# A change to a kernel

A Trainium2 kernel in raw Bass. Each change is traced through the code before it is run; then its result is given, and at the end why.

## The inputs

From the reference program:

~~~python
kernel_name = 'mk_conv_attn_hybrid_d2_conv_nchw256_r4_12e807'
~~~

The reference program's inputs, by name, type and shape:

~~~text
x: float32 [4, 64, 16, 16]
L0_conv_w1: float32 [16, 64]
L0_conv_gamma: float32 [16]
L0_conv_beta: float32 [16]
L0_conv_mean: float32 [16]
L0_conv_var: float32 [16]
L0_conv_w2: float32 [196, 16]
L0_conv_b2: float32 [196]
L0_conv_wp: float32 [64, 64]
L1_attn_Wq: float32 [64, 512]
L1_attn_Wk: float32 [64, 512]
L1_attn_Wv: float32 [64, 512]
L1_attn_Wo: float32 [512, 64]
L1_ffn_Wr: float32 [64, 8]
L1_ffn_br: float32 [8]
L1_ffn_W1: float32 [8, 64, 128]
L1_ffn_b1: float32 [8, 128]
L1_ffn_W2: float32 [8, 128, 64]
L1_ffn_b2: float32 [8, 64]
L1_ffn_gamma: float32 [64]
L1_ffn_beta: float32 [64]
~~~

## The kernel

This version passes the check below. Parts that the changes do not touch are left out, as marked.

~~~python
from contextlib import ExitStack
import concourse.bass as bass
from concourse import mybir
F32 = mybir.dt.float32
BF16 = mybir.dt.bfloat16
I32 = mybir.dt.int32
U32 = mybir.dt.uint32
ALU = mybir.AluOpType
ACT = mybir.ActivationFunctionType
AX = mybir.AxisListType
P = 128
B, C, H, W = 4, 64, 16, 16
HW = H * W
BH = B // 2
TOK = P
NS = HW // TOK
NT = BH * NS * 2
NQ = BH * NS
K = 7
PAD = K // 2
GC = 16
G = C // GC
CR = C // 4
HP = H // 2
WINR = K + 1
TAP0 = 2 * W - 1
TAPS = TAP0 + P + 1
EDGES = [*range(PAD), *range(W - PAD, W)]
PARTS = [(1, 1), (1, 2), (1, 3), (2, 1), (2, 2), (3, 1)]
BIAS0 = CR * len(PARTS)
HEADS = 8
EXP = 8
FF = 128
TOPK = 2
CAPACITY = -(-B * HW * 5 // (4 * EXP))
EPS = 1e-5
BANK = 512
NBANK = 8
C_ID, C_REP, C_PAIR, C_BLK, C_MASK = 0, P, 2 * P, 3 * P, 4 * P
C_GROUP = C_MASK + 4
C_MEAN = C_GROUP + 2 * G
C_END = C_MEAN + 1
HV = 5
VPART, GPART = slice(0, HV), slice(HV, HEADS)
WARM = {"start": 7, "group": 4, "taps": 4, "bands": 6, "half": 1, "products": 2, "norm1": 2, "gk": 3, "scores": 3,
        "softmax": 2, "softmax_end": 4, "z": 3, "m": 4, "output": 2, "norm2": 2, "routing": 3, "second": 1, "norm3": 0}
CHUNKS = [
    ("gn", "V"), ("w1T", "V"), ("w2T", "A"), ("wrep", "V"), ("y0", "A"), ("bn", "V"), ("y1", "A"),
    ("x0", "A"), ("x1", "A"), ("x2", "A"), ("x3", "A"),
    ("wpT", "A"),
    ("w0", "V"), ("w1", "A"), ("w2", "V"), ("w3", "A"), ("w4", "V"), ("w5", "A"), ("w6", "V"), ("w7", "A"),
    ("d0", "V"), ("d1", "A"), ("d2", "V"), ("d3", "A"),
    ("t0", "A"), ("t1", "A"), ("t2", "A"), ("t3", "A"),
    ("wvT", "A"), ("b1T", "A"),
    ("gram", "V"), ("eT", "A"), ("gk0", "V"), ("gk1", "A"), ("gks", "V"), ("attn0", "A"), ("attn1", "A"), ("astat", "V"),
    ("o0", "O"), ("o1", "O"), ("o2", "O"), ("o3", "O"), ("z0", "V"), ("z1", "A"), ("m", "V"),
    ("t2T", "A"), ("fT", "A"), ("fsum", "V"), ("logits", "V"),
    ("h0", "A"), ("h1", "A"), ("h2", "A"), ("h3", "A"), ("h4", "A"), ("h5", "A"),
    ("h6", "A"), ("h7", "A"), ("ffn0", "V"), ("ffn1", "V"), ("ffn2", "V"), ("ffn3", "V"), ("nT0", "V"), ("nT1", "V"),
]
INDEX = {name: j for j, (name, _) in enumerate(CHUNKS)}
FIRST = [(t, k, l) for t in range(BH) for k in range(TOPK) for l in range(2)]
def reads_until(j):
    return sum(1 for _, r in CHUNKS[:j + 1] if r == CHUNKS[j][1])
def build(nc, d, out):
    with ExitStack() as ctx:
        def sb(name, shape, dt=F32):
            return ctx.enter_context(nc.sbuf_tensor(name, shape, dt))
        def sem(name):
            return ctx.enter_context(nc.semaphore(name))
        consts = sb("consts", [P, C_END])
        ident = consts[:, C_ID:C_ID + P]
# ... lines 73 to 81 left out
        w1 = sb("w1", [CR, C])
# ... lines 83 to 86 left out
        w2T = sb("w2T", [CR + 1, G * K * K])
# ... lines 88 to 98 left out
        wo = sb("wo", [P, HEADS, C])
# ... lines 100 to 116 left out
        w1T = sb("w1T", [P, P])
        taps = sb("taps", [P, G, 1 + len(EDGES), TAPS], BF16)
# ... lines 119 to 130 left out
        gram = sb("gram", [P, BH, P])
        gk = sb("gk", [P, BH, HEADS, C])
        a = sb("a", [P, HEADS, BH, C])
        ac = sb("ac", [P, HEADS, BH, C])
        asq = sb("asq", [P, HEADS, BH, C])
        amax = sb("amax", [P, HEADS, BH])
        ast = sb("ast", [P, 2, HEADS, BH])
        asc = sb("asc", [P, 2, HEADS, BH])
        wqs = sb("wqs", [P, HEADS])
        wks = sb("wks", [P, HEADS])
        ar = sb("ar", [P, HEADS, BH])
        prob = sb("prob", [P, HEADS, BH, C])
        rsum = sb("rsum", [P, HEADS, BH])
        wos = sb("wos", [P, HEADS, BH, C])
# ... lines 145 to 147 left out
        t2T = sb("t2T", [P, BH, HW])
        f = sb("f", [P, NT, C])
        fT = sb("fT", [P, BH, HW])
# ... lines 151 to 166 left out
        ps = ctx.enter_context(nc.psum_tensor("ps", [P, NBANK, BANK], F32))
        def bank(name):
            return ps[:, INDEX[name] % NBANK, :]
        written = sem("psum_written")
        read_v = sem("psum_read_by_vector")
        read_a = sem("psum_read_by_scalar")
        read_o = sem("psum_output_read_by_scalar")
        v_seq = sem("vector_steps")
        dma = {k: sem("loaded_" + k) for k in ("const", "x", "w1", "bn", "w2", "wp", "wq", "wk", "wv", "wo", "wr", "w_ffn", "fb1", "fb2", "gb", "br")}
        stored = sem("stored")
        const = {k: sem("made_" + k) for k in ("wq", "wr", "taps", "gram", "m", "xp", "wpg", "ones", "eps", "zeros")}
        made = {k: sem("sb_" + k) for k in (
            "w2c", "taps", "bns", "bnab", "bn_var", "bn_std", "gmv", "g_var", "g_std", "xn", "yc",
            "wks", "wqs", "qk", "c", "cr", "ast", "a_var", "a_std", "asq", "a", "amax", "prob", "rr", "wos_g", "wos_v", "ar",
            "rl", "logit", "exp1", "logit2", "exp2", "dtop", "etop", "pick", "picked", "w1s", "w2s", "b2s", "fb", "res", "gate",
            "e", "f", "n", "f_g", "n_g", "e_rs", "f_rs", "n_rs", "f_nb", "n_nb", "attn_out", "u", "e_var", "e_std", "f_var", "f_std", "n_var", "n_std")}
        block = ctx.enter_context(nc.Block())
        def tap_view(g, v, lo, hi):
            at = TAP0 - PAD
            return taps[:, g, v, at:at + K * W].rearrange("p (i j) -> p i j", j=W)[:, :, lo:hi]
        def wait_chunk(eng, name):
            eng.wait_ge(written, INDEX[name] + 1)
        def wait_read(eng, name):
            j = INDEX[name]
            eng.wait_ge({"V": read_v, "A": read_a, "O": read_o}[CHUNKS[j][1]], reads_until(j))
        def involution_reads(eng, copy, names, read):
            for name in names:
                wait_chunk(eng, name)
                src = bank(name)
                if name == "wpT":
                    copy(wpT[:, :], src[:, 0:C]).then_inc(read, 1)
                    continue
                i = int(name[1:])
                if name[0] == "x":
                    t_, q = divmod(4 * i, HP)
                    copy(xw[:, t_, q:q + 4, :], src).then_inc(read, 1)
                elif name[0] == "w":
                    g, w0 = i % G, 8 * (i // G)
                    copy(wt[:, :, :, :, :, g, w0:w0 + 8].rearrange("p l t q r w -> p (l t q) r w"),
                         src.rearrange("p (w r q) -> p q r w", w=8, r=2)).then_inc(read, 1)
                else:
                    t_, s = divmod(i, NS)
                    copy(dsb[:, :, t_, 8 * s:8 * s + 8, :].rearrange("p g h w -> p h g w"),
                         src.rearrange("p (h g w) -> p h g w", h=8, g=G)).then_inc(read, 1)
        def edge_taps(copy, v, done):
            w = EDGES[v - 1]
            lo, hi = max(0, PAD - w), min(K, W + PAD - w)
            at = TAP0 - PAD
            dst = taps[:, :, v, at:at + K * W].rearrange("p g (i j) -> p g i j", j=W)[:, :, :, lo:hi]
            copy(dst, w2c[:, :, :, lo:hi]).then_inc(done, 1)
        @block.sync
        def _(sp):
            sp.dma_start(x[:, :, :], d["x"].rearrange("(t u) c h w -> (u c) t (h w)", t=BH)).then_inc(dma["x"], 16)
            for i, name in enumerate(("gamma", "beta", "mean", "var")):
                sp.dma_start(bnv[:, i:i + 1], d["L0_conv_" + name].rearrange("(c o) -> c o", o=1)).then_inc(dma["bn"], 16)
            sp.dma_start(w2l[:, :, 0:CR], d["L0_conv_w2"].rearrange("(g k) c -> k g c", g=G)).then_inc(dma["w2"], 16)
            sp.dma_start(w2l[:, :, CR:CR + 1], d["L0_conv_b2"].rearrange("(g k o) -> k g o", g=G, o=1), allow_slow_non_contiguous=True).then_inc(dma["w2"], 16)
# ... lines 224 to 244 left out
        def _(pool):
            def zero(ap, name):
                return pool.memset(ap, 0.0).then_inc(const[name], 1)
# ... lines 248 to 260 left out
                edge_taps(pool.tensor_copy, v, made["taps"])
# ... lines 262 to 267 left out
            def wide(v):
                return v.unsqueeze(3).to_broadcast([P, HEADS - HV, BH, C])
            pool.wait_ge(made["amax"], 2)
            pool.tensor_tensor(ac[:, GPART, :, :], a[:, GPART, :, :], wide(amax[:, GPART, :]), ALU.subtract).then_inc(made["c"], 1)
            pool.wait_ge(made["c"], 1)
            pool.wait_ge(made["ar"], 1)
            pool.tensor_tensor(ac[:, GPART, :, :], ac[:, GPART, :, :], wide(ar[:, GPART, :]), ALU.mult).then_inc(made["cr"], 1)
            pool.wait_ge(made["rr"], 2)
            pool.wait_ge(dma["wo"], 32)
            pool.tensor_tensor(wos[:, GPART, :, :], wo[:, GPART, :].unsqueeze(2).to_broadcast([P, HEADS - HV, BH, C]),
                               wide(rsum[:, GPART, :]), ALU.mult).then_inc(made["wos_g"], 1)
            pool.wait_ge(made["f"], NQ)
            pool.wait_ge(made["f_g"], NQ)
            for i in range(BH):
                pool.wait_ge(made["b2s"], i + 1)
                pool.tensor_tensor(fb[:, 4 * i:4 * i + 4, :].rearrange("p (s l) c -> p s (l c)", s=NS), f[:, 4 * i:4 * i + 4, :].rearrange("p (s l) c -> p s (l c)", s=NS),
                                   b2s[:, 2 * i:2 * i + 2, :].rearrange("p l c -> p (l c)").unsqueeze(1).to_broadcast([P, NS, P]), ALU.add).then_inc(made["fb"], 1)
        @block.scalar
        def _(act):
            act.dma_start(consts[:, :], d["consts"]).then_inc(dma["const"], 16)
            act.dma_start(w1[:, :], d["L0_conv_w1"]).then_inc(dma["w1"], 16)
            act.preload_act_table(ACT.Sqrt)
            def copy(dst, src):
                return act.activation(dst, src, ACT.Copy)
            def root(k, i):
                _, mv, sd, _ = norms[k]
                act.wait_ge(made[k + "_var"], i + 1)
                act.activation(sd[:, 2 * i:2 * i + 2], mv[:, 2 * i:2 * i + 2, 1], ACT.Sqrt, bias=eps[:, :]).then_inc(made[k + "_std"], 1)
            def apply(k, dst, src, i):
                _, _, sd, nb = norms[k]
                j = 2 * i + 1
                act.wait_ge(made[k + "_nb"], i + 1)
                act.activation(dst[:, j, :], src[:, j, :], ACT.Identity, scale=sd[:, j:j + 1], bias=nb[:, i:i + 1]).then_inc(made[k + "_g"], 1)
            def read_input(i):
                wait_chunk(act, f"t{i}")
                copy(t[:, 2 * i:2 * i + 2, :], bank(f"t{i}")[:, 0:P]).then_inc(read_a, 1)
            def read_output(i):
                act.wait_ge(made["attn_out"], i + 1)
                copy(t2[:, 2 * i:2 * i + 2, :], bank(f"o{i}")[:, 0:P]).then_inc(read_o, 1)
            act.wait_ge(const["eps"], 1)
            act.wait_ge(dma["bn"], 64)
            act.activation(bn_t[:, 0:1], bnv[:, 3:4], ACT.Sqrt, bias=eps[0:CR, :]).then_inc(made["bn_std"], 1)
            act.wait_ge(made["g_var"], 1)
            act.activation(gr[:, :], gd[:, :], ACT.Sqrt, bias=eps[:, :]).then_inc(made["g_std"], 1)
            wait_chunk(act, "w2T")
            copy(w2T[:, :], bank("w2T")[0:CR + 1, 0:G * K * K]).then_inc(read_a, 1)
            act.wait_ge(made["bns"], 1)
            for l in range(2):
                wait_chunk(act, f"y{l}")
                src = bank(f"y{l}").rearrange("p (q r w) -> p q r w", r=2, w=W)
                act.activation(yf[:, :, :, l, :].rearrange("p w r q -> p q r w"), src, ACT.Relu,
                               bias=bns[:, 1:2], scale=bns[:, 0:1]).then_inc(read_a, 1)
            act.wait_ge(made["w2c"], 1)
            act.wait_ge(const["taps"], 2)
            for v in (3, 4):
                edge_taps(copy, v, made["taps"])
            involution_reads(act, copy, [c for c, r in CHUNKS[INDEX["x0"]:INDEX["d3"] + 1] if r == "A"], read_a)
            for i in range(NQ):
                read_input(i)
                root("e", i)
            wait_chunk(act, "wvT")
            copy(wvT[:, :, :], bank("wvT")[:, 0:HEADS // 2 * C]).then_inc(read_a, 1)
            wait_chunk(act, "b1T")
            copy(fb1T[:, :], bank("b1T")[:, 0:EXP]).then_inc(read_a, 1)
            wait_chunk(act, "eT")
            copy(eT[:, :, :], bank("eT")).then_inc(read_a, 1)
            wait_chunk(act, "gk1")
            copy(gk[:, 1, :, :], bank("gk1")).then_inc(read_a, 1)
            for i in range(2):
                hs = slice(i * HEADS // 2, (i + 1) * HEADS // 2)
                wait_chunk(act, f"attn{i}")
                act.activation(asq[:, hs, :, :], bank(f"attn{i}"), ACT.Square).then_inc(made["asq"], 1)
            for i in range(2):
                hs = slice(i * HEADS // 2, (i + 1) * HEADS // 2)
                copy(a[:, hs, :, :], bank(f"attn{i}")).then_inc(read_a, 1)
            act.wait_ge(made["a_var"], 1)
            act.activation(ar[:, :, :], asc[:, 1, :, :], ACT.Sqrt, bias=eps[:, :]).then_inc(made["a_std"], 1)
            act.preload_act_table(ACT.Exp)
            act.wait_ge(made["ast"], 1)
            act.activation(prob[:, VPART, :, :], ac[:, VPART, :, :], ACT.Exp).then_inc(made["prob"], 1)
            act.wait_ge(made["cr"], 1)
            act.activation(prob[:, GPART, :, :], ac[:, GPART, :, :], ACT.Exp).then_inc(made["prob"], 1)
            act.preload_act_table(ACT.Sqrt)
            wait_chunk(act, "z1")
            copy(z[:, 1, :, :, :], bank("z1")).then_inc(read_a, 1)
            for i in range(NQ):
                read_output(i)
            root("f", 0)
            root("f", 1)
            apply("f", f, t2, 0)
            root("f", 2)
            apply("f", f, t2, 1)
            root("f", 3)
            apply("f", f, t2, 2)
            apply("f", f, t2, 3)
            act.preload_act_table(ACT.Exp)
            act.wait_ge(dma["gb"], 64)
            wait_chunk(act, "t2T")
            act.activation(t2T[:, :, :], bank("t2T"), ACT.Identity, bias=gb[:, 1:2]).then_inc(read_a, 1)
            wait_chunk(act, "fT")
            copy(fT[:, :, :], bank("fT")).then_inc(read_a, 1)
            act.wait_ge(made["logit"], 1)
            act.activation(rt[:, 1, :, :], rt[:, 0, :, :], ACT.Exp).then_inc(made["exp1"], 1)
            act.wait_ge(made["logit2"], 1)
            act.activation(rt[:, 1, :, :], rt[:, 0, :, :], ACT.Exp).then_inc(made["exp2"], 1)
            act.wait_ge(made["dtop"], 1)
            act.activation(gate[:, :, 1:2], rs[:, 4, 0:B].unsqueeze(2), ACT.Exp).then_inc(made["etop"], 1)
            act.preload_act_table(ACT.Gelu)
            act.wait_ge(made["pick"], 1)
            _, chosen = nc.values_load_multi_w_load_instructions(
                pick[0:1, :, :].rearrange("p b k -> p (b k)"), engines=[act.engine], min_val=0, max_val=EXP - 1,
                skip_runtime_bounds_check_because="pick keeps the low three bits only, so it is below EXP")
            act.wait_ge(read_a, reads_until(INDEX["b1T"]))
            for i, (t_, k, l) in enumerate(FIRST):
                b = 2 * t_ + l
                wait_chunk(act, f"h{i}")
                act.activation(h[:, b, k, :], bank(f"h{i}")[:, 0:HW], ACT.Gelu, bias=fb1T[:, bass.ds(chosen[TOPK * b + k], 1)]).then_inc(read_a, 1)
            act.preload_act_table(ACT.Sqrt)
            root("n", 0)
# ... lines 387 to 394 left out
        def _(dve):
            steps = [0]
            def mark(ins):
                steps[0] += 1
                ins.then_inc(v_seq, 1)
            def after_mark():
                dve.wait_ge(v_seq, steps[0])
            def link(ins):
                mark(ins)
                after_mark()
            def newton(cases):
                for r, _, tmp in cases:
                    ins = dve.tensor_tensor(tmp, r, r, ALU.mult)
                link(ins)
                for _, v, tmp in cases:
                    ins = dve.scalar_tensor_tensor(tmp, tmp, -0.5, v, ALU.mult, ALU.mult)
                link(ins)
                for r, _, tmp in cases:
                    ins = dve.scalar_tensor_tensor(r, tmp, 1.5, r, ALU.add, ALU.mult)
                link(ins)
            counted = {}
            def stats(k, src, i):
                for j in (2 * i, 2 * i + 1):
                    ins = dve.bn_stats(norms[k][0][:, j, :], src[:, j, :])
                mark(ins)
                counted[k, i] = steps[0]
            def moments(k, i):
                st, mv, _, _ = norms[k]
                dve.wait_ge(v_seq, counted[k, i])
                dve.bn_aggr(mv[:, 2 * i, :], st[:, 2 * i, :])
                dve.bn_aggr(mv[:, 2 * i + 1, :], st[:, 2 * i + 1, :]).then_inc(made[k + "_var"], 1)
            def invert(k, i):
                sd = norms[k][2][:, 2 * i:2 * i + 2]
                dve.wait_ge(made[k + "_std"], i + 1)
                dve.reciprocal(sd, sd).then_inc(made[k + "_rs"], 1)
            def shift(k, i):
                _, mv, sd, nb = norms[k]
                j = 2 * i + 1
                dve.wait_ge(made[k + "_var"], i + 1)
                dve.wait_ge(made[k + "_rs"], i + 1)
                dve.scalar_tensor_tensor(nb[:, i:i + 1], mv[:, j, 0:1], -1.0, sd[:, j:j + 1], ALU.mult, ALU.mult).then_inc(made[k + "_nb"], 1)
            def apply(k, dst, src, i, tiles=1):
                _, mv, sd, _ = norms[k]
                dve.wait_ge(made[k + "_var"], i + 1)
                dve.wait_ge(made[k + "_rs"], i + 1)
                for j in range(2 * i, 2 * i + tiles):
                    ins = dve.tensor_scalar(dst[:, j, :], src[:, j, :], mv[:, j, 0:1], sd[:, j:j + 1], ALU.subtract, ALU.mult)
                ins.then_inc(made[k], 1)
            def add_output(i):
                dve.wait_ge(made["fb"], i // NS + 1)
                wait_chunk(dve, f"ffn{i}")
                dve.tensor_tensor(u[:, 2 * i:2 * i + 2, :].rearrange("p i c -> p (i c)"), bank(f"ffn{i}")[:, 0:P],
                                  fb[:, 2 * i:2 * i + 2, :].rearrange("p i c -> p (i c)"), ALU.add).then_inc(read_v, 1)
            dve.memset(eps[:, :], EPS).then_inc(const["eps"], 1)
            dve.memset(zeros[:, :], 0.0).then_inc(const["zeros"], 1)
            dve.memset(ones[:, :], 1.0).then_inc(const["ones"], 1)
            dve.memset(bn_ab[:, 0:1], 0.0)
            link(dve.memset(bn_ab[:, 1:2], 1.0))
            dve.memset(taps[:, G // 2:, :, :], 0.0).then_inc(const["taps"], 1)
            dve.wait_ge(dma["x"], 16)
            for i in range(BH):
# ... lines 456 to 460 left out
            dve.wait_ge(made["gmv"], 1)
            wait_chunk(dve, "gn")
            dve.tensor_copy(gs[:, :, :], bank("gn")[:, 0:2 * BH]).then_inc(read_v, 1)
            dve.wait_ge(read_v, reads_until(INDEX["gn"]))
            link(dve.tensor_tensor(gd[:, :], gmv[:, :, 0], gs[:, :, 0], ALU.subtract))
            link(dve.tensor_tensor(gd[:, :], gd[:, :], gd[:, :], ALU.mult))
            dve.tensor_tensor(gd[:, :], gd[:, :], gs[:, :, 1], ALU.add).then_inc(made["g_var"], 1)
            dve.wait_ge(made["g_var"], 1)
            dve.tensor_scalar(gve[:, :], gd[:, :], EPS, None, ALU.add)
            wait_chunk(dve, "w1T")
            dve.tensor_copy(w1T[:, :], bank("w1T")[:, 0:P]).then_inc(read_v, 1)
            dve.wait_ge(dma["bn"], 64)
            dve.tensor_scalar(bn_t[:, 3:4], bnv[:, 3:4], EPS, None, ALU.add)
            dve.wait_ge(made["bn_std"], 1)
            dve.reciprocal(bn_t[:, 1:2], bn_t[:, 0:1])
            dve.wait_ge(made["g_std"], 1)
            link(dve.reciprocal(gr[:, :], gr[:, :]))
            newton([(gr[:, :], gve[:, :], gn_t[:, :]), (bn_t[:, 1:2], bn_t[:, 3:4], bn_t[:, 2:3])])
            mark(dve.tensor_tensor(bn_ab[0:CR, 0:1], bnv[:, 0:1], bn_t[:, 1:2], ALU.mult))
            for i in range(BH):
                dve.tensor_scalar(xp[:, i, PAD:PAD + H, :], x[:, i, :].rearrange("p (h w) -> p h w", h=H),
                                  gs[:, i, 0:1], gr[:, i:i + 1], ALU.subtract, ALU.mult).then_inc(made["xn"], 1)
                after_mark()
                if i == 0:
                    mark(dve.tensor_tensor(bn_t[:, 2:3], bnv[:, 2:3], bn_ab[0:CR, 0:1], ALU.mult))
                else:
                    dve.tensor_tensor(bn_ab[0:CR, 1:2], bnv[:, 1:2], bn_t[:, 2:3], ALU.subtract).then_inc(made["bnab"], 1)
            dve.wait_ge(dma["const"], 16)
            wait_chunk(dve, "wrep")
            src = bank("wrep")[:, 0:G * K * K]
            link(dve.tensor_copy(w2a[:, :], src))
            dve.scalar_tensor_tensor(w2r[:, :], w2a[:, :], mask[:, 2:3], src, ALU.mult, ALU.add).then_inc(read_v, 1)
            dve.wait_ge(read_v, reads_until(INDEX["wrep"]))
            link(dve.tensor_copy(w2b[:, :], w2r[:, :]))
            wait_chunk(dve, "bn")
            dve.tensor_copy(bns[:, :], bank("bn")[:, 0:2]).then_inc(made["bns"], 1)
            dve.wait_ge(made["bns"], 1)
            dve.sem_inc(read_v, 1)
            dve.scalar_tensor_tensor(w2c[:, :, :, :].rearrange("p g i j -> p (g i j)"), w2b[:, :], mask[:, 3:4], w2r[:, :], ALU.mult, ALU.add).then_inc(made["w2c"], 1)
            dve.wait_ge(made["w2c"], 1)
            dve.wait_ge(const["taps"], 2)
            at = TAP0 - PAD
            dve.tensor_copy(taps[:, :, 0, at:at + K * W].rearrange("p g (i j) -> p g i j", j=W)[:, :, :, 0:K], w2c[:, :, :, :]).then_inc(made["taps"], 1)
            for v in (5, 6):
                edge_taps(dve.tensor_copy, v, made["taps"])
            def split_y(half):
                ws = slice(8 * half, 8 * half + 8)
                wait_read(dve, "y1")
                def flat(v):
                    return v[:, ws, :, :, :].rearrange("p w r l q -> p (w r l q)")
                link(dve.tensor_copy(flat(ya), flat(yf)))
                link(dve.scalar_tensor_tensor(flat(yr), flat(ya), mask[:, 0:1], flat(yf), ALU.mult, ALU.add))
                link(dve.tensor_copy(flat(yb), flat(yr)))
                dve.scalar_tensor_tensor(flat(yc), flat(yb), mask[:, 1:2], flat(yr), ALU.mult, ALU.add).then_inc(made["yc"], 1)
            mine = [c for c, r in CHUNKS[INDEX["x0"]:INDEX["d3"] + 1] if r == "V"]
            split_y(0)
# ... lines 517 to 519 left out
            dve.wait_ge(dma["wk"], 32)
            dve.reduce_sum(wks[:, :], wk[:, :].rearrange("p (h e) -> p h e", h=HEADS), AX.X).then_inc(made["wks"], 1)
            for l in range(2):
                r = slice(l * C, (l + 1) * C)
                dve.reduce_sum(wqs[r, :], wq[r, :, l, :], AX.X).then_inc(made["wqs"], 1)
            for i in range(NQ):
                wait_read(dve, f"t{i}")
                stats("e", t, i)
                if i > 0:
                    invert("e", i - 1)
                moments("e", i)
                if i > 0:
                    apply("e", e, t, i - 1, 2)
            invert("e", NQ - 1)
            apply("e", e, t, NQ - 1, 2)
            dve.wait_ge(const["gram"], 1)
            wait_chunk(dve, "gram")
            gr_ps = bank("gram")[:, 0:BH * P].rearrange("p (t q) -> p t q", t=BH)
            for l in range(2):
                r = slice(l * C, (l + 1) * C)
                ins = dve.tensor_copy(gram[r, :, r], gr_ps[r, :, r])
            ins.then_inc(read_v, 1)
            wait_chunk(dve, "gk0")
            dve.tensor_copy(gk[:, 0, :, :], bank("gk0")).then_inc(read_v, 1)
            dve.wait_ge(made["wqs"], 2)
            wait_chunk(dve, "gks")
            dve.tensor_tensor(ast[:, 0, :, :], bank("gks")[:, 0:BH * HEADS].rearrange("p (t h) -> p h t", t=BH),
                              wqs[:, :].unsqueeze(2).to_broadcast([P, HEADS, BH]), ALU.mult).then_inc(read_v, 1)
            def wide(v):
                return v.unsqueeze(3).to_broadcast([P, HV, BH, C])
            for i in range(2):
                hs = slice(i * HEADS // 2, (i + 1) * HEADS // 2)
                dve.wait_ge(made["asq"], i + 1)
                ins = dve.reduce_sum(ast[:, 1, hs, :], asq[:, hs, :, :], AX.X)
            ins.then_inc(made["a"], 1)
            wait_read(dve, "attn0")
            dve.reduce_max(amax[:, 0:HEADS // 2, :], a[:, 0:HEADS // 2, :, :], AX.X).then_inc(made["amax"], 1)
            wait_chunk(dve, "astat")
            dve.tensor_copy(asc[:, :, :, :], bank("astat")[:, 0:4 * HEADS]).then_inc(read_v, 1)
            dve.wait_ge(read_v, reads_until(INDEX["astat"]))
            mu, v = asc[:, 0, :, :].rearrange("p h t -> p (h t)"), asc[:, 1, :, :].rearrange("p h t -> p (h t)")
            link(dve.tensor_tensor(mu, mu, mu, ALU.mult))
            dve.tensor_tensor(v, v, mu, ALU.subtract).then_inc(made["a_var"], 1)
            wait_read(dve, "attn1")
            dve.reduce_max(amax[:, HEADS // 2:, :], a[:, HEADS // 2:, :, :], AX.X).then_inc(made["amax"], 1)
            dve.wait_ge(made["a_std"], 1)
            dve.reciprocal(ar[:, :, :], ar[:, :, :]).then_inc(made["ar"], 1)
            dve.wait_ge(made["amax"], 2)
            link(dve.tensor_tensor(ac[:, VPART, :, :], a[:, VPART, :, :], wide(amax[:, VPART, :]), ALU.subtract))
            dve.wait_ge(made["ar"], 1)
            dve.tensor_tensor(ac[:, VPART, :, :], ac[:, VPART, :, :], wide(ar[:, VPART, :]), ALU.mult).then_inc(made["ast"], 1)
            dve.wait_ge(made["prob"], 1)
            link(dve.reduce_sum(rsum[:, VPART, :], prob[:, VPART, :, :], AX.X))
            dve.reciprocal(rsum[:, VPART, :], rsum[:, VPART, :]).then_inc(made["rr"], 1)
            dve.wait_ge(made["prob"], 2)
            link(dve.reduce_sum(rsum[:, GPART, :], prob[:, GPART, :, :], AX.X))
            dve.reciprocal(rsum[:, GPART, :], rsum[:, GPART, :]).then_inc(made["rr"], 1)
            dve.wait_ge(made["rr"], 1)
            dve.wait_ge(dma["wo"], 32)
            dve.tensor_tensor(wos[:, VPART, :, :], wo[:, VPART, :].unsqueeze(2).to_broadcast([P, HV, BH, C]), wide(rsum[:, VPART, :]), ALU.mult).then_inc(made["wos_v"], 1)
            wait_chunk(dve, "z0")
            dve.tensor_copy(z[:, 0, :, :, :], bank("z0")).then_inc(read_v, 1)
            dve.wait_ge(const["m"], 1)
            wait_chunk(dve, "m")
            for l in range(2):
                r = slice(l * C, (l + 1) * C)
                ins = dve.tensor_copy(m[r, :, l, :], bank("m")[r, 0:BH * C].rearrange("p (t j) -> p t j", t=BH))
            ins.then_inc(read_v, 1)
            for step, i in (stats, 0), (stats, 1), (moments, 0), (stats, 2), (moments, 1), (invert, 0), (stats, 3), (shift, 0), (invert, 1), (moments, 2), \
                    (apply, 0), (shift, 1), (moments, 3), (apply, 1), (invert, 2), (invert, 3), (shift, 2), (shift, 3), (apply, 2), (apply, 3):
                if step is stats:
                    wait_read(dve, f"o{i}")
                    stats("f", t2, i)
                elif step is apply:
                    apply("f", f, t2, i)
                else:
                    step("f", i)
            wait_chunk(dve, "fsum")
            dve.wait_ge(dma["wr"], 32)
            dve.tensor_tensor(rl[:, :, :, :].rearrange("p t l e -> p t (l e)"), wr[:, :, :].rearrange("p l e -> p (l e)").unsqueeze(1).to_broadcast([P, BH, 2 * EXP]),
                              bank("fsum")[:, 0:BH].unsqueeze(2).to_broadcast([P, BH, 2 * EXP]), ALU.mult).then_inc(read_v, 1)
            dve.wait_ge(dma["br"], 16)
            wait_chunk(dve, "logits")
            L, E = rt[:, 0, :, :], rt[:, 1, :, :]
            def over(v):
                return v.unsqueeze(2).to_broadcast([P, B, EXP])
            dve.tensor_tensor(L, bank("logits")[:, 0:B * EXP].rearrange("p (b e) -> p b e", b=B),
                              br[:, :].unsqueeze(1).to_broadcast([P, B, EXP]), ALU.add).then_inc(read_v, 1)
            wait_read(dve, "logits")
            mx, sm, ld, sc = rs[:, 0, 0:B], rs[:, 1, 0:B], rs[:, 2, :], rs[:, 3, :]
# ... lines 610 to 617 left out
            link(dve.tensor_scalar(sc, ld, float(CAPACITY) / HW, 1.0, ALU.mult, ALU.min))
            dve.tensor_tensor(L, E, sc.unsqueeze(1).to_broadcast([P, B, EXP]), ALU.mult).then_inc(made["logit2"], 1)
            dve.wait_ge(made["exp2"], 1)
            for b in range(B):
# ... lines 622 to 658 left out
            def result(i):
                wait_read(dve, "t2T")
                dve.wait_ge(dma["gb"], 64)
                wait_chunk(dve, f"nT{i}")
                dve.scalar_tensor_tensor(res[:, i, :], bank(f"nT{i}")[:, 0:HW], gb[:, 0:1], t2T[:, i, :], ALU.mult, ALU.add).then_inc(made["res"], 1)
# ... lines 664 to 679 left out
        def _(pe):
            def begin(name):
                j = INDEX[name]
                if j >= NBANK:
                    wait_read(pe, CHUNKS[j - NBANK][0])
                return bank(name)
            def mm(dst, lhsT, rhs, start=True, stop=True):
                return pe.matmul(dst, lhsT, rhs, start=start, stop=stop)
            def keep_warm(name, n):
                dst = begin(name)
                for _ in range(n):
                    mm(dst, zeros[:, 0:P], zeros[:, :])
# ... lines 692 to 709 left out
            dst = begin("wrep")
            wait_read(pe, "w2T")
            mm(dst[:, 0:G * K * K], rep[0:CR + 1, :], w2T[:, :]).then_inc(written, 1)
            keep_warm("y0", WARM["taps"])
            wait_read(pe, "w1T")
            pe.wait_ge(made["xn"], BH)
            for l in range(2):
                r = slice(l * C, (l + 1) * C)
                mm(begin(f"y{l}"), w1T[r, :], xp[r, :, PAD:PAD + H, :]).then_inc(written, 1)
                if l == 0:
                    dst = begin("bn")
                    pe.wait_ge(made["bnab"], 1)
                    mm(dst[:, 0:2], rep[0:CR + 1, :], bn_ab[:, :]).then_inc(written, 1)
            pe.wait_ge(const["xp"], 2)
            for i in range(4):
                dst = begin(f"x{i}")
# ... lines 726 to 734 left out
            keep_warm("w0", WARM["bands"])
            pe.wait_ge(made["taps"], 1 + len(EDGES))
            for half in range(2):
                if half == 1:
                    keep_warm("w4", WARM["half"])
                pe.wait_ge(made["yc"], half + 1)
                dsts = [begin(f"w{G * half + g}") for g in range(G)]
                for g in range(G):
                    for w in range(8 * half, 8 * half + 8):
                        v = EDGES.index(w) + 1 if w in EDGES else 0
                        for r in range(2):
                            at = TAP0 - W * r - w
                            c0 = ((w - 8 * half) * 2 + r) * 2 * BH * HP
                            ins = mm(dsts[g][:, c0:c0 + 2 * BH * HP], taps[:, g, v, at:at + P], yc[:, w, r, :, :])
                    ins.then_inc(written, 1)
            keep_warm("d0", WARM["products"])
            for i in range(8):
                wait_read(pe, f"w{i}")
            for i in range(4):
                t_, s = divmod(i, NS)
                wait_read(pe, f"x{i}")
                dst = begin(f"d{i}")
                for j in range(4):
                    q = 4 * s + j
                    for l in range(2):
                        ins = mm(dst[l * C:(l + 1) * C, j * P:(j + 1) * P], xw[:, t_, q, l * C:(l + 1) * C], wt[:, l, t_, q, :, :, :])
                ins.then_inc(written, 1)
            pe.wait_ge(const["wpg"], 1)
            for i in range(4):
                t_, s = divmod(i, NS)
# ... lines 765 to 776 left out
            pe.wait_ge(dma["fb1"], 16)
            pe.transpose(dst[:, 0:EXP], fb1[:, :], ident[0:EXP, 0:EXP]).then_inc(written, 1)
            gram_, eT_ = begin("gram"), begin("eT")
            for i in range(NQ):
                t_, s = divmod(i, NS)
                pe.wait_ge(made["e"], i + 1)
                last = mm(gram_[:, t_ * P:(t_ + 1) * P], e[:, 2 * i:2 * i + 2, :], e[:, 2 * i:2 * i + 2, :], s == 0, s == NS - 1)
                if i == NQ - 1:
                    last.then_inc(written, 1)
                ins = pe.transpose(eT_[:, i * P:(i + 1) * P], e[:, 2 * i:2 * i + 2, :], ident)
                if i == NQ - 1:
                    ins.then_inc(written, 1)
                keep_warm("gk0", WARM["norm1"])
            pe.wait_ge(dma["wk"], 32)
            wait_read(pe, "gram")
            for t_ in range(BH):
                mm(begin(f"gk{t_}"), gram[:, t_, :], wk[:, :]).then_inc(written, 1)
            dst = begin("gks")
            pe.wait_ge(made["wks"], 1)
            for t_ in range(BH):
                ins = mm(dst[:, t_ * HEADS:(t_ + 1) * HEADS], gram[:, t_, :], wks[:, :])
            ins.then_inc(written, 1)
            pe.wait_ge(dma["wq"], 32)
            keep_warm("attn0", WARM["gk"])
            wait_read(pe, "gk0")
# ... lines 802 to 806 left out
                    ins = mm(dst[:, q * P:(q + 1) * P], wq[:, hd, :, :], gk[:, :, hd, :])
                ins.then_inc(written, 1)
            for i in range(2):
                pe.wait_ge(made["asq"], i + 1)
                keep_warm("astat", WARM["scores"])
            dst = begin("astat")
            pe.wait_ge(made["a"], 1)
            mm(dst[:, 0:4 * HEADS], blk, ast[:, :, :, :]).then_inc(written, 1)
            wait_read(pe, "t3")
            for i, (name, count) in enumerate((("a_var", 1), ("ar", 1), ("prob", 1), ("prob", 2))):
                pe.wait_ge(made[name], count)
                mm(begin(f"o{i}")[:, 0:P], ident, t[:, 2 * i:2 * i + 2, :], True, False).then_inc(written, 1)
                keep_warm("z0", WARM["softmax"])
            keep_warm("z0", WARM["softmax_end"])
            dsts = [begin(f"z{l}") for l in range(2)]
            pe.wait_ge(made["wos_v"], 1)
            for hd in range(HEADS):
                if hd == HV:
                    pe.wait_ge(made["wos_g"], 1)
                for l in range(2):
                    r = slice(l * C, (l + 1) * C)
                    for t_ in range(BH):
                        c0 = (hd // 2 * BH + t_) * C
                        o = slice(hd % 2 * C, hd % 2 * C + C)
                        ins = mm(dsts[l][o, c0:c0 + C], prob[r, hd, t_, :], wos[r, hd, t_, :])
                    if hd == HEADS - 1:
                        ins.then_inc(written, 1)
            keep_warm("m", WARM["z"])
            wait_read(pe, "wvT")
            dst = begin("m")
            for l in range(2):
                wait_read(pe, f"z{l}")
            for i in range(HEADS // 2):
                for l in range(2):
                    ins = mm(dst[l * C:(l + 1) * C, 0:BH * C], wvT[:, i, :], z[:, l, i, :, :], i == 0, i == HEADS // 2 - 1)
            ins.then_inc(written, 1)
            keep_warm("t2T", WARM["m"])
            wait_read(pe, "eT")
            wait_read(pe, "m")
            for i in range(NQ):
                t_, s = divmod(i, NS)
                mm(bank(f"o{i}")[:, 0:P], eT[:, t_, s * TOK:(s + 1) * TOK], m[:, t_, :, :], False, True).then_inc(made["attn_out"], 1)
            dst = begin("t2T")
            for i in range(NQ):
                wait_read(pe, f"o{i}")
                ins = pe.transpose(dst[:, i * P:(i + 1) * P], t2[:, 2 * i:2 * i + 2, :], ident)
                if i == NQ - 1:
                    ins.then_inc(written, 1)
                keep_warm("fT", WARM["output"])
            fT_, fsum_ = begin("fT"), begin("fsum")
            for i in range(NQ):
                t_, s = divmod(i, NS)
                pe.wait_ge(made["f"], i + 1)
                pe.wait_ge(made["f_g"], i + 1)
                last = pe.transpose(fT_[:, i * P:(i + 1) * P], f[:, 2 * i:2 * i + 2, :], ident)
                if i == NQ - 1:
                    last.then_inc(written, 1)
                ins = mm(fsum_[:, t_:t_ + 1], f[:, 2 * i:2 * i + 2, :], meanw, s == 0, s == NS - 1)
# ... lines 865 to 868 left out
            dst = begin("logits")
            pe.wait_ge(const["ones"], 1)
            wait_read(pe, "fsum")
            mm(dst[:, 0:B * EXP], ones[:, :], rl[:, :, :, :]).then_inc(written, 1)
            for name in ("logit", "exp1", "logit2", "exp2"):
                pe.wait_ge(made[name], 1)
                keep_warm("h0", WARM["routing"])
            wait_read(pe, "fT")
            for i, (t_, k, l) in enumerate(FIRST):
                r = slice(l * C, (l + 1) * C)
                pe.wait_ge(made["w1s"], i + 1)
                mm(begin(f"h{i}")[:, 0:HW], w1s[r, t_, k, :], fT[r, t_, :]).then_inc(written, 1)
            for i in range(NQ):
                t_, s = divmod(i, NS)
# ... lines 883 to 899 left out
NAMES = ["x", "L0_conv_w1", "L0_conv_gamma", "L0_conv_beta", "L0_conv_mean", "L0_conv_var", "L0_conv_w2", "L0_conv_b2",
# ... lines 901 to 917 left out
def kernel(**inputs):
    import numpy as np
    import concourse.bacc as bacc
    from concourse.bass_utils import run_bass_kernel_spmd
    nc = bacc.Bacc("TRN2", target_bir_lowering=False, num_devices=1)
    arrays = {"in_" + k: np.ascontiguousarray(inputs[k]) for k in NAMES}
    arrays["in_consts"] = shape_constants(np)
    dram = {k[3:]: nc.dram_tensor(k, v.shape, F32, kind="ExternalInput").ap() for k, v in arrays.items()}
    out = nc.dram_tensor("out", (B, C, H, W), F32, kind="ExternalOutput").ap()
    build(nc, dram, out)
    r = run_bass_kernel_spmd(nc, [arrays], core_ids=[0])
    return r.results[0]["out"]
~~~

## The check

Each version is built for the chip and then run in the instruction-level simulator with its race detector on. The run must end, and the outputs must be finite and agree with the reference within bounds. A version can fail by a data race, a semaphore race, a deadlock, NaN or inf, wrong values, a read of memory that it has not written, or a refusal by the build. The simulator fills memory that was never written with NaN and refuses most reads of bytes that still belong to an earlier tile.

## Change 1, to the kernel above

~~~diff
--- before.py
+++ after.py
@@ -42,18 +42,18 @@
 C_END = C_MEAN + 1
 HV = 5
 VPART, GPART = slice(0, HV), slice(HV, HEADS)
-WARM = {"start": 7, "group": 4, "taps": 4, "bands": 6, "half": 1, "products": 2, "norm1": 2, "gk": 3, "scores": 3,
-        "softmax": 2, "softmax_end": 4, "z": 3, "m": 4, "output": 2, "norm2": 2, "routing": 3, "second": 1, "norm3": 0}
+WARM = {"start": 7, "group": 4, "taps": 4, "bands": 6, "half": 1, "products": 3, "norm1": 2, "gk": 2, "scores": 3,
+        "softmax": 2, "softmax_end": 4, "z": 0, "m": 4, "output": 2, "norm2": 2, "routing": 3, "second": 1, "norm3": 0}
 CHUNKS = [
-    ("gn", "V"), ("w1T", "V"), ("w2T", "A"), ("wrep", "V"), ("y0", "A"), ("bn", "V"), ("y1", "A"),
+    ("gn", "V"), ("w1T", "A"), ("w2T", "A"), ("wrep", "V"), ("y0", "A"), ("bn", "V"), ("y1", "A"),
     ("x0", "A"), ("x1", "A"), ("x2", "A"), ("x3", "A"),
     ("wpT", "A"),
-    ("w0", "V"), ("w1", "A"), ("w2", "V"), ("w3", "A"), ("w4", "V"), ("w5", "A"), ("w6", "V"), ("w7", "A"),
+    ("w0", "A"), ("w1", "A"), ("w2", "V"), ("w3", "A"), ("w4", "V"), ("w5", "A"), ("w6", "V"), ("w7", "A"),
     ("d0", "V"), ("d1", "A"), ("d2", "V"), ("d3", "A"),
     ("t0", "A"), ("t1", "A"), ("t2", "A"), ("t3", "A"),
     ("wvT", "A"), ("b1T", "A"),
     ("gram", "V"), ("eT", "A"), ("gk0", "V"), ("gk1", "A"), ("gks", "V"), ("attn0", "A"), ("attn1", "A"), ("astat", "V"),
-    ("o0", "O"), ("o1", "O"), ("o2", "O"), ("o3", "O"), ("z0", "V"), ("z1", "A"), ("m", "V"),
+    ("o0", "O"), ("o1", "O"), ("o2", "O"), ("o3", "O"), ("z0", "V"), ("z1", "A"), ("z2", "V"), ("z3", "A"), ("m", "V"),
     ("t2T", "A"), ("fT", "A"), ("fsum", "V"), ("logits", "V"),
     ("h0", "A"), ("h1", "A"), ("h2", "A"), ("h3", "A"), ("h4", "A"), ("h5", "A"),
     ("h6", "A"), ("h7", "A"), ("ffn0", "V"), ("ffn1", "V"), ("ffn2", "V"), ("ffn3", "V"), ("nT0", "V"), ("nT1", "V"),
@@ -177,7 +177,7 @@
         const = {k: sem("made_" + k) for k in ("wq", "wr", "taps", "gram", "m", "xp", "wpg", "ones", "eps", "zeros")}
         made = {k: sem("sb_" + k) for k in (
             "w2c", "taps", "bns", "bnab", "bn_var", "bn_std", "gmv", "g_var", "g_std", "xn", "yc",
-            "wks", "wqs", "qk", "c", "cr", "ast", "a_var", "a_std", "asq", "a", "amax", "prob", "rr", "wos_g", "wos_v", "ar",
+            "gram_a", "m_a", "wks", "wqs", "qk", "c", "cr", "ast", "a_var", "a_std", "asq", "a", "amax", "prob", "rr", "wos_g", "wos_v", "ar",
             "rl", "logit", "exp1", "logit2", "exp2", "dtop", "etop", "pick", "picked", "w1s", "w2s", "b2s", "fb", "res", "gate",
             "e", "f", "n", "f_g", "n_g", "e_rs", "f_rs", "n_rs", "f_nb", "n_nb", "attn_out", "u", "e_var", "e_std", "f_var", "f_std", "n_var", "n_std")}
         block = ctx.enter_context(nc.Block())
@@ -309,6 +309,8 @@
             act.activation(bn_t[:, 0:1], bnv[:, 3:4], ACT.Sqrt, bias=eps[0:CR, :]).then_inc(made["bn_std"], 1)
             act.wait_ge(made["g_var"], 1)
             act.activation(gr[:, :], gd[:, :], ACT.Sqrt, bias=eps[:, :]).then_inc(made["g_std"], 1)
+            wait_chunk(act, "w1T")
+            copy(w1T[:, :], bank("w1T")[:, 0:P]).then_inc(read_a, 1)
             wait_chunk(act, "w2T")
             copy(w2T[:, :], bank("w2T")[0:CR + 1, 0:G * K * K]).then_inc(read_a, 1)
             act.wait_ge(made["bns"], 1)
@@ -329,6 +331,9 @@
             copy(wvT[:, :, :], bank("wvT")[:, 0:HEADS // 2 * C]).then_inc(read_a, 1)
             wait_chunk(act, "b1T")
             copy(fb1T[:, :], bank("b1T")[:, 0:EXP]).then_inc(read_a, 1)
+            act.wait_ge(const["gram"], 1)
+            wait_chunk(act, "gram")
+            copy(gram[C:, :, C:], bank("gram")[C:, 0:BH * P].rearrange("p (t q) -> p t q", t=BH)[:, :, C:]).then_inc(made["gram_a"], 1)
             wait_chunk(act, "eT")
             copy(eT[:, :, :], bank("eT")).then_inc(read_a, 1)
             wait_chunk(act, "gk1")
@@ -348,8 +353,12 @@
             act.wait_ge(made["cr"], 1)
             act.activation(prob[:, GPART, :, :], ac[:, GPART, :, :], ACT.Exp).then_inc(made["prob"], 1)
             act.preload_act_table(ACT.Sqrt)
-            wait_chunk(act, "z1")
-            copy(z[:, 1, :, :, :], bank("z1")).then_inc(read_a, 1)
+            for i in range(2):
+                wait_chunk(act, f"z{2 * i + 1}")
+                copy(z[:, 1, 2 * i:2 * i + 2, :, :], bank(f"z{2 * i + 1}")[:, 0:BANK // 2]).then_inc(read_a, 1)
+            act.wait_ge(const["m"], 1)
+            wait_chunk(act, "m")
+            copy(m[C:, :, 1, :], bank("m")[C:, 0:BH * C].rearrange("p (t j) -> p t j", t=BH)).then_inc(made["m_a"], 1)
             for i in range(NQ):
                 read_output(i)
             root("f", 0)
@@ -467,8 +476,6 @@
             dve.tensor_tensor(gd[:, :], gd[:, :], gs[:, :, 1], ALU.add).then_inc(made["g_var"], 1)
             dve.wait_ge(made["g_var"], 1)
             dve.tensor_scalar(gve[:, :], gd[:, :], EPS, None, ALU.add)
-            wait_chunk(dve, "w1T")
-            dve.tensor_copy(w1T[:, :], bank("w1T")[:, 0:P]).then_inc(read_v, 1)
             dve.wait_ge(dma["bn"], 64)
             dve.tensor_scalar(bn_t[:, 3:4], bnv[:, 3:4], EPS, None, ALU.add)
             dve.wait_ge(made["bn_std"], 1)
@@ -535,10 +542,7 @@
             dve.wait_ge(const["gram"], 1)
             wait_chunk(dve, "gram")
             gr_ps = bank("gram")[:, 0:BH * P].rearrange("p (t q) -> p t q", t=BH)
-            for l in range(2):
-                r = slice(l * C, (l + 1) * C)
-                ins = dve.tensor_copy(gram[r, :, r], gr_ps[r, :, r])
-            ins.then_inc(read_v, 1)
+            dve.tensor_copy(gram[0:C, :, 0:C], gr_ps[0:C, :, 0:C]).then_inc(read_v, 1)
             wait_chunk(dve, "gk0")
             dve.tensor_copy(gk[:, 0, :, :], bank("gk0")).then_inc(read_v, 1)
             dve.wait_ge(made["wqs"], 2)
@@ -571,20 +575,18 @@
             dve.wait_ge(made["prob"], 1)
             link(dve.reduce_sum(rsum[:, VPART, :], prob[:, VPART, :, :], AX.X))
             dve.reciprocal(rsum[:, VPART, :], rsum[:, VPART, :]).then_inc(made["rr"], 1)
+            dve.wait_ge(made["rr"], 1)
+            dve.wait_ge(dma["wo"], 32)
+            dve.tensor_tensor(wos[:, VPART, :, :], wo[:, VPART, :].unsqueeze(2).to_broadcast([P, HV, BH, C]), wide(rsum[:, VPART, :]), ALU.mult).then_inc(made["wos_v"], 1)
             dve.wait_ge(made["prob"], 2)
             link(dve.reduce_sum(rsum[:, GPART, :], prob[:, GPART, :, :], AX.X))
             dve.reciprocal(rsum[:, GPART, :], rsum[:, GPART, :]).then_inc(made["rr"], 1)
-            dve.wait_ge(made["rr"], 1)
-            dve.wait_ge(dma["wo"], 32)
-            dve.tensor_tensor(wos[:, VPART, :, :], wo[:, VPART, :].unsqueeze(2).to_broadcast([P, HV, BH, C]), wide(rsum[:, VPART, :]), ALU.mult).then_inc(made["wos_v"], 1)
-            wait_chunk(dve, "z0")
-            dve.tensor_copy(z[:, 0, :, :, :], bank("z0")).then_inc(read_v, 1)
+            for i in range(2):
+                wait_chunk(dve, f"z{2 * i}")
+                dve.tensor_copy(z[:, 0, 2 * i:2 * i + 2, :, :], bank(f"z{2 * i}")[:, 0:BANK // 2]).then_inc(read_v, 1)
             dve.wait_ge(const["m"], 1)
             wait_chunk(dve, "m")
-            for l in range(2):
-                r = slice(l * C, (l + 1) * C)
-                ins = dve.tensor_copy(m[r, :, l, :], bank("m")[r, 0:BH * C].rearrange("p (t j) -> p t j", t=BH))
-            ins.then_inc(read_v, 1)
+            dve.tensor_copy(m[0:C, :, 0, :], bank("m")[0:C, 0:BH * C].rearrange("p (t j) -> p t j", t=BH)).then_inc(read_v, 1)
             for step, i in (stats, 0), (stats, 1), (moments, 0), (stats, 2), (moments, 1), (invert, 0), (stats, 3), (shift, 0), (invert, 1), (moments, 2), \
                     (apply, 0), (shift, 1), (moments, 3), (apply, 1), (invert, 2), (invert, 3), (shift, 2), (shift, 3), (apply, 2), (apply, 3):
                 if step is stats:
@@ -748,11 +750,10 @@
                             ins = mm(dsts[g][:, c0:c0 + 2 * BH * HP], taps[:, g, v, at:at + P], yc[:, w, r, :, :])
                     ins.then_inc(written, 1)
             keep_warm("d0", WARM["products"])
-            for i in range(8):
-                wait_read(pe, f"w{i}")
+            wait_read(pe, "w6")
+            wait_read(pe, "w7")
             for i in range(4):
                 t_, s = divmod(i, NS)
-                wait_read(pe, f"x{i}")
                 dst = begin(f"d{i}")
                 for j in range(4):
                     q = 4 * s + j
@@ -789,6 +790,7 @@
                 keep_warm("gk0", WARM["norm1"])
             pe.wait_ge(dma["wk"], 32)
             wait_read(pe, "gram")
+            pe.wait_ge(made["gram_a"], 1)
             for t_ in range(BH):
                 mm(begin(f"gk{t_}"), gram[:, t_, :], wk[:, :]).then_inc(written, 1)
             dst = begin("gks")
@@ -818,7 +820,7 @@
                 mm(begin(f"o{i}")[:, 0:P], ident, t[:, 2 * i:2 * i + 2, :], True, False).then_inc(written, 1)
                 keep_warm("z0", WARM["softmax"])
             keep_warm("z0", WARM["softmax_end"])
-            dsts = [begin(f"z{l}") for l in range(2)]
+            dsts = [begin(f"z{j}") for j in range(4)]
             pe.wait_ge(made["wos_v"], 1)
             for hd in range(HEADS):
                 if hd == HV:
@@ -826,23 +828,25 @@
                 for l in range(2):
                     r = slice(l * C, (l + 1) * C)
                     for t_ in range(BH):
-                        c0 = (hd // 2 * BH + t_) * C
+                        c0 = (hd % 4 // 2 * BH + t_) * C
                         o = slice(hd % 2 * C, hd % 2 * C + C)
-                        ins = mm(dsts[l][o, c0:c0 + C], prob[r, hd, t_, :], wos[r, hd, t_, :])
-                    if hd == HEADS - 1:
+                        ins = mm(dsts[hd // 4 * 2 + l][o, c0:c0 + C], prob[r, hd, t_, :], wos[r, hd, t_, :])
+                    if hd % 4 == 3:
                         ins.then_inc(written, 1)
             keep_warm("m", WARM["z"])
             wait_read(pe, "wvT")
             dst = begin("m")
-            for l in range(2):
-                wait_read(pe, f"z{l}")
             for i in range(HEADS // 2):
+                if i % 2 == 0:
+                    wait_read(pe, f"z{i}")
+                    wait_read(pe, f"z{i + 1}")
                 for l in range(2):
                     ins = mm(dst[l * C:(l + 1) * C, 0:BH * C], wvT[:, i, :], z[:, l, i, :, :], i == 0, i == HEADS // 2 - 1)
             ins.then_inc(written, 1)
             keep_warm("t2T", WARM["m"])
             wait_read(pe, "eT")
             wait_read(pe, "m")
+            pe.wait_ge(made["m_a"], 1)
             for i in range(NQ):
                 t_, s = divmod(i, NS)
                 mm(bank(f"o{i}")[:, 0:P], eT[:, t_, s * TOK:(s + 1) * TOK], m[:, t_, :, :], False, True).then_inc(made["attn_out"], 1)
~~~

### Trace

1. The diff in order.
- `WARM`: "products" 2→3, "gk" 3→2, "z" 3→0; counts of dummy matmuls.
- `CHUNKS`: readers of `w1T` and `w0` go from V to A; `z2` (V) and `z3` (A) are inserted before `m`, so every chunk from `m` on moves two places. `INDEX`, `bank` and `reads_until` follow.
- Two semaphores: `gram_a`, `m_a`.
- Scalar: copies `w1T`; copies the upper diagonal block of `gram`; copies halves `z1`, `z3`; copies the upper half of `m`.
- Vector: loses the `w1T` copy; copies only the lower blocks of `gram` and `m`; `wos_v` moves ahead of the GPART reciprocal; copies `z0`, `z2`.
- PE: eight `w` waits and four `x` waits become waits for `w6` and `w7`; new waits on `gram_a` and `m_a`; four z banks; the z increments move to `hd % 4 == 3`; z waits move inside the `m` loop.

2. Index table, since `bank` is `INDEX[name] % NBANK`. gn 0, w1T 1, w2T 2, wrep 3, y0 4, bn 5, y1 6, x0–x3 7–10, wpT 11, w0–w7 12–19, d0–d3 20–23, t0–t3 24–27, wvT 28, b1T 29, gram 30, eT 31, gk0 32, gk1 33, gks 34, attn0 35, attn1 36, astat 37, o0–o3 38–41, z0–z3 42–45, m 46, t2T 47, fT 48. The six chunks from o0 to z1 keep their numbers; m was 44 and is now 46.

3. `w1T`: does its new reader agree with the counts? Scalar copies `w1T` then `w2T`, in chunk order, so `read_a` is 1 after `w1T` and 2 after `w2T`. `wait_read(pe, "w1T")` asks for `read_a >= 1`. On vector, `wrep` now needs `read_v >= 2`, and gn plus wrep supply 2. The removed copy stood between the `gve` write and the `bn_t[:, 3:4]` write; neither used `w1T`, and the later `link(dve.reciprocal(gr...))` is a completion wait before `newton` reads them. Consistent.

4. `w0` on scalar: the list comprehension gives scalar x0–x3, wpT, w0, w1, w3, w5, w7, d1, d3, still in index order. Vector's `mine` becomes w2, w4, w6, d0, d2. The lines that consume `mine` are left out, so how they interleave with `split_y(1)` is not visible and is not judged.

5. Trimmed PE waits: does `w7` cover x0–x3, w0, w1, w3 and w5? `wait_read(pe, "w7")` needs the count of all A chunks through 19, which scalar reaches only after those copies; the ScalarE queue is strict FIFO by the Trainium skill's PSUM page. `w6` likewise covers w2 and w4 on vector. All inputs of the `d` matmuls are covered.

6. `gram`: scalar reads partitions 64–127 of bank 6 while vector reads 0–63. The PSUM page of the Trainium skill says different quadrants of one bank may be accessed together, so no collision. PE waits `wait_read(pe, "gram")` and `made["gram_a"] >= 1` before the gk matmuls, which also precedes reuse of bank 6 by o0. Scalar waits `const["gram"]` before writing, as vector does.

7. `wos_v` earlier: `dve.wait_ge(made["rr"], 1)` directly follows the first increment and covers `rsum[:, VPART, :]`. Pool still waits for 2. No change of meaning.

8. z banks. `begin("z0")` (42, bank 2) waits for gks; `z1` (bank 3) for attn0; `z2` (44, bank 4) for attn1; `z3` (45, bank 5) for astat. All four were read long before: `astat` and the attn copies precede `a_var`, which PE waited on. In the loop, hd=0 writes `dsts[0]`, `dsts[1]` at c0=0 and 64; hd=3 writes c0=128 and 192 and increments for z0 then z1; hd=4 writes `dsts[2]`, `dsts[3]` at c0=0; hd=7 increments for z2 then z3. `written` thus reaches 43, 44, 45, 46 in index order. Each half is 4×64=256 columns, matching `[:, 0:BANK // 2]`, and the destination `z[:, 0, 2 * i:2 * i + 2, :, :]` holds 2×2×64=256.

9. `m`: which bank does it take, and who held it? 46 % 8 = 6, and `CHUNKS[46 - 8]` is chunk 38, `o0`, also bank 6. PE reaches `keep_warm("m", WARM["z"])`; with n=0 the loop issues nothing, but `dst = begin(name)` runs first. `begin` executes `wait_read(pe, "o0")`, that is `wait_ge(read_o, 1)`.

10. Who raises `read_o`? Only `read_output`: `act.wait_ge(made["attn_out"], i + 1)` followed by the copy with `.then_inc(read_o, 1)`. Who raises `attn_out`? PE itself, in `mm(bank(f"o{i}")[:, 0:P], eT[...], m[...], False, True).then_inc(made["attn_out"], 1)`, which stands after the whole `m` block. The first `o0` matmul, with `True, False`, increments only `written`. So at `begin("m")` `read_o` is 0 and cannot rise until PE passes that very wait.

11. Does anything else break the ring? Scalar, after z1 and z3, waits `wait_chunk(act, "m")`, `written >= 47`, while PE has brought it to 46. Vector, after z0 and z2, waits for the same value. Pool contributes nothing to `read_o`. Before the change m was 44, bank 4, whose former holder attn1 was read early; t2T was 45, bank 5, held by astat; and fT at 46 took o0's bank only after `wait_read(pe, f"o{i}")`. The two inserted chunks bring `m` onto the still open accumulation of o0.

12. Remaining places, briefly. The `m` copies split at partition 64 with `m_a` waited by PE, and `wait_read(pe, f"z{i}")` with `wait_read(pe, f"z{i + 1}")` at i=0 and i=2 covers z0–z3; both are sound but lie beyond the stuck wait. `keep_warm("t2T")` at 47 would likewise ask for o1's read before `attn_out`, a second cycle of the same kind.

13. Weighing: the printed lines before `m` show no race or bad operand in the changed parts. The cycle PE `begin("m")` → `read_o` → scalar `read_output` → `attn_out` → PE holds on every schedule, and no output can be stored past it. The unseen use of `mine` could only bring an earlier fault. The forecast is a deadlock.

Verdict before the run: it deadlocks (chance of passing: 2 in 100).

### Result

The version deadlocked.

~~~text
DeadlockException: Deadlock detected!
simulate(): machine quiescent with 29 timeline(s) still parked — deadlock:
  core 0 I-112: parked on SemWait { wait: SyncWait { sync_type: semaphore, id: 177, ant_name: Some("sb_f"), wait_mode: sem_ge_imm, wait_value: Some(4), wait_reg: None }, receive_overhead_ns: 8 }
  core 0 I-1297: parked on SemWait { wait: SyncWait { sync_type: semaphore, id: 103, ant_name: Some("psum_output_read_by_scalar"), wait_mode: sem_ge_imm, wait_value: Some(1), wait_reg: None }, receive_overhead_ns: 12 }
  core 0 I-210: parked on SemWait { wait: SyncWait { sync_type: semaphore, id: 100, ant_name: Some("psum_written"), wait_mode: sem_ge_imm, wait_value: Some(47), wait_reg: None }, receive_overhead_ns: 8 }
[cut]
~~~

## Trying a fix

Steps 9 to 11 found this fault. I-1297 is parked on `psum_output_read_by_scalar` at 1, the `begin("m")` wait for o0; I-210 wants `psum_written` at 47, which is m. A repair must place m and t2T in banks that z0 and z1 free, with matching holder waits. The message is cut.

~~~diff
--- before.py
+++ after.py
@@ -166,6 +166,8 @@
         norms = {k: (sb(k + "_st", [P, NT, 6]), sb(k + "_mv", [P, NT, 2]), sb(k + "_sd", [P, NT]), sb(k + "_nb", [P, NQ])) for k in "efn"}
         ps = ctx.enter_context(nc.psum_tensor("ps", [P, NBANK, BANK], F32))
+        def bank_of(j):
+            return (j + 4 if j >= INDEX["m"] else j) % NBANK
         def bank(name):
-            return ps[:, INDEX[name] % NBANK, :]
+            return ps[:, bank_of(INDEX[name]), :]
         written = sem("psum_written")
         read_v = sem("psum_read_by_vector")
@@ -684,5 +686,6 @@
                 j = INDEX[name]
                 if j >= NBANK:
-                    wait_read(pe, CHUNKS[j - NBANK][0])
+                    held = max(k for k in range(j) if bank_of(k) == bank_of(j))
+                    wait_read(pe, CHUNKS[held][0])
                 return bank(name)
             def mm(dst, lhsT, rhs, start=True, stop=True):
~~~

From m on, every bank moves by four: m, t2T, fT and fsum take banks 2 to 5 after z0 to z3; logits, h0, h1 and h2 take 6, 7, 0 and 1 after o0 to o3, all read by then. From h3 on the holder is again eight chunks back. Counts stay unchanged, and the four z banks remain. The risk is a left-out line that computes a bank itself, or a fault past the old stall; both look unlikely. Chance of passing: 90 in 100.

The patched version passed the check.

The run confirms that the shifted banks clear both cycles and that the check finds no second fault behind them; the patched version was not run on a chip. It cures the fault: `o0` to `o3` stay open while `m` and `t2T` take banks already read. All four z banks and every changed line remain, and the holder waits of `m` and `t2T` fall on reads that the `m` loop waits for anyway. The "must" before the patch is too strict: any bank would do for `m` and `t2T` whose last holder is read without anything from `attn_out`, with the wait for that read. Reordering `CHUNKS` alone would not do, because `written` counts the chunks in the order in which PE finishes them.

## Why change 1 failed

The rule comes from the code: `begin` waits for the reader of the bank's last holder, and that reader must not depend on what the waiting PE issues afterwards. Before the change the old places of `m` and `t2T` gave them banks whose reads needed nothing from `attn_out`.

A chip would hang too: the Trainium skill's page on debugging hangs lists an unsatisfiable set of semaphore waits as a cause.

The trace in hindsight. The forecast was right, and steps 9 and 10 decided it.

Step 8 has one false reason: "`astat` and the attn copies precede `a_var`". `wait_read(dve, "attn1")` stands after the `a_var` increment, so `attn1` is covered by PE's wait on `ar`, and by `begin("z2")` itself. The conclusion holds.

Step 12's second cycle, `keep_warm("t2T")` on `o1`, was never reached in the failing run; the patched version removes it by putting `t2T` in the bank of `z1`. Step 4 left the use of `mine` open. The failing run got past it and the patched version passed with those lines untouched, so they work, though how they interleave with `split_y(1)` stays unseen.

To carry over. When chunks are inserted, moved or removed in a list whose index picks the PSUM bank, recompute for every chunk from the first changed place on which one last held its bank, and check that its reader does not need something the waiting engine issues only afterwards.
